# A change to a kernel

A Trainium2 kernel in raw Bass. Each change is traced through the code before it is run; then its result is given, and at the end why.

## The inputs

From the reference program:

~~~python
kernel_name = 'mk_seq_postln_d1_jaxref_r4_52b46f'
~~~

The reference program's inputs, by name, type and shape:

~~~text
L0_attn_x: float32 [4, 2048, 256]
L0_attn_Wq: float32 [256, 256]
L0_attn_bq: float32 [256]
L0_attn_Wk: float32 [256, 64]
L0_attn_bk: float32 [64]
L0_attn_Wv: float32 [256, 64]
L0_attn_bv: float32 [64]
L0_attn_Wo: float32 [256, 256]
L0_attn_bo: float32 [256]
L0_ffn_gate_w: float32 [32, 256]
L0_ffn_e_bias: float32 [32]
L0_ffn_up_w: float32 [32, 128, 256]
L0_ffn_down_w: float32 [32, 256, 128]
L0_ffn_shared_up_w: float32 [512, 256]
L0_ffn_shared_down_w: float32 [256, 512]
~~~

## The kernel

This version passes the check below. Parts that the changes do not touch are left out, as marked.

~~~python
import numpy as np
import concourse.bass as bass
from concourse import mybir
from concourse.alu_op_type import AluOpType as ALU
from contextlib import ExitStack
B, T, D = 4, 2048, 256
NH, NG, DH = 16, 4, 16
HPG = NH // NG
NE, FI, NSH = 32, 128, 512
NX = NE + NSH // FI
NGR, EPG, TOPG, TOPK = 8, 4, 4, 6
EPS = 1e-5
P = 128
C = D // P
NT = T // P
CH = 512
TPC = CH // P
NC = T // CH
QKV = D + 2 * NG * DH
QK = D + NG * DH
ROW = 64
M_ROW = 3 * DH
# ... lines 23 to 28 stand in the diff
    ACT = mybir.ActivationFunctionType
    AX = mybir.AxisListType
    ctx = ExitStack()
    with ctx:
        def sb(name, shape, dt, where=ctx):
            return where.enter_context(nc.sbuf_tensor(name, shape, dt))
        def pb(name, shape, dt, where):
            return where.enter_context(nc.psum_tensor(name, shape, dt))
        def sems(where, *names):
            return [where.enter_context(nc.semaphore(n)) for n in names]
        up_w = sb("up_w", [P, NX, C, 2, FI], f16)
        dn_w = sb("dn_w", [P, NX, 2 * D], f16)
        qkv_w = sb("qkv_w", [P, C, 2, QKV], f16)
        wo_w = sb("wo_w", [P, C, 2 * D], f16)
        gate_w = sb("gate_w", [P, C, 2, NE], f16)
        cos_t = sb("cos_t", [P, NT, DH], f32)
        sin_t = sb("sin_t", [P, NT, DH], f32)
        b_qkv = sb("b_qkv", [P, QKV], f32)
        b_o = sb("b_o", [P, D], f32)
        b_e = sb("b_e", [P, NE], f32)
        id32 = sb("id32", [P, P], f32)
        id16 = sb("id16", [P, P], f16)
        idb = sb("idb", [P, P], bf16)
        fut = sb("fut", [P, P], bf16)
        attn = sb("attn", [P, NT * D], f32)
        xhl = attn[:, :].bitcast(f16).rearrange("p (s c t) -> p s c t", s=2, c=C)
        def retire(names):
            numbers = [s.num for s in names]
            assert numbers == list(range(numbers[0], numbers[0] + len(numbers)))
            nc.all_engine_barrier(sems_to_clear=range(numbers[0], numbers[0] + len(numbers)))
        st = ExitStack()
        with st:
            w_stage = sb("w_stage", [P, 2 * NX * C * FI], f32, st)
            s_stage = sb("s_stage", [P, C * (QKV + D + NE)], f32, st)
            n_up = NX * C * FI
            qo, oo, go = 0, C * QKV, C * (QKV + D)
            s_const, s_wup, s_wdn, s_small, s_whi, s_wlo = S = sems(
# ... lines 66 to 80 left out
            def _(sp):
                sp.dma_start(s_stage[:, qo:oo], wqkv).then_inc(s_small, 16)
                sp.dma_start(s_stage[:, oo:go], wo).then_inc(s_small, 16)
                sp.dma_start(s_stage[:, go:go + C * NE], gate).then_inc(s_small, 16)
                sp.dma_start(w_stage[:, 0:n_up], up).then_inc(s_wup, 16)
                sp.dma_start(w_stage[:, n_up:2 * n_up], down).then_inc(s_wdn, 16)
                for dst, src in consts:
                    sp.dma_start(dst, src).then_inc(s_const, 16)
                sp.wait_ge(s_const, 16 * len(consts))
            @block.scalar
            def _(act):
                for s, src, scale, hi, _lo in splits:
                    act.wait_ge(s, 48 if s is s_small else 16)
                    nc.scalar.activation(hi, src, ACT.Copy, scale=scale).then_inc(s_whi, 1)
            @block.vector
            def _(dve):
                for n, (s, src, scale, hi, lo) in enumerate(splits):
                    dve.wait_ge(s_whi, n + 1)
                    nc.vector.scalar_tensor_tensor(out=lo, in0=src, scalar=scale, in1=hi,
                                                   op0=ALU.mult, op1=ALU.subtract).then_inc(s_wlo, 1)
                dve.wait_ge(s_wlo, len(splits))
            del block
            nblk = S
        retire(nblk)
        with nc.Fori(0, B) as b:
            qkv_ctx = ExitStack()
# ... lines 107 to 116 stand in the diff
                x1t = sb("x1t", [P, 2, C, T], f16, ffn_ctx)
                ct = sb("ct", [P, T], f16, ffn_ctx)
                sel_w = sb("sel_w", [P, NX, P], f16, ffn_ctx)
                route(nc, sb, pb, sems, retire, b, x, select, sel_w, attn, wo_w, b_o, gate_w, b_e, id32, id16, x1, x1t, ct)
                with nc.Fori(0, NC) as n:
                    experts(nc, sb, pb, sems, retire, b, n, up_w, dn_w, sel_w, x1, x1t, ct, out)
def w_v(ap, width):
    return ap.rearrange("p (c n) -> p c n", n=width)
def project(nc, sb, pb, sems, retire, b, xt, xhl, qkv_w, b_qkv, cos_t, sin_t, id16, qs, ks, vs):
    f32, f16 = mybir.dt.float32, mybir.dt.float16
    ACT = mybir.ActivationFunctionType
    ph = ExitStack()
    with ph:
        xs = [sb(f"xs{n}", [P, C, CH], f32, ph) for n in range(2)]
        qkv = [sb(f"qkv{n}", [P, QKV], f32, ph) for n in range(2)]
        rc = [sb(f"rc{n}", [P, QK], f32, ph) for n in range(2)]
        rs = [sb(f"rs{n}", [P, QK], f32, ph) for n in range(2)]
        rot = [sb(f"rot{n}", [P, QK], f32, ph) for n in range(2)]
        qt = [sb(f"qt{n}", [P, NH * ROW], f16, ph) for n in range(2)]
        kt = [sb(f"kt{n}", [P, NG * 2 * P], f16, ph) for n in range(2)]
# ... lines 137 to 149 stand in the diff
            return qt[n][:, :].rearrange("p (h r) -> p h r", r=ROW)
        def k_rows(n, par, at):
            return kt[n][:, :].rearrange("p (g c) -> p g c", g=NG)[:, :, par * (P + ROW) + at:par * (P + ROW) + at + DH]
        ph2 = ExitStack()
        with ph2:
            block = ph2.enter_context(nc.Block())
            @block.sync
            def _(sp):
                for c in range(NC):
                    if c >= 2:
                        sp.wait_ge(s_xlo, c - 1)
                    sp.dma_start(xs[c % 2][:, :, :], xt[bass.ds(b, 1), :, :, c * CH:(c + 1) * CH].rearrange("o p c t -> p (o c) t")
                                 ).then_inc(s_x[c % 2], 16)
            @block.tensor
            def _(pe):
                for s in range(NT + 2):
                    if s < NT:
                        i = s
                        pe.wait_ge(s_xlo, i // TPC + 1)
                        if i >= 2:
                            pe.wait_ge(s_qkv, i - 1)
                        n = 0
                        for c in range(C):
                            for xp, wp in ((0, 0), (0, 1), (1, 0)):
                                mm = nc.tensor.matmul(pj[i % 2][:, 0:QKV], xhl[:, xp, c, i * P:(i + 1) * P], qkv_w[:, c, wp, :],
                                                      start=(n == 0), stop=(n == 3 * C - 1))
                                n += 1
                        mm.then_inc(s_proj, 1)
                    if s >= 2:
                        i = s - 2
                        pe.wait_ge(s_lo, 2 * i + 2 * 1)
                        if i >= 2:
                            pe.wait_ge(s_tqe, i - 1)
                            pe.wait_ge(s_tke, i - 1)
                        for j in range(8):
                            nc.tensor.transpose(tq[i % 2][:, j * P:(j + 1) * P], qt[i % 2][:, j * P:(j + 1) * P], id16[:, :])
                        for j in range(8):
                            mm = nc.tensor.transpose(tk[i % 2][:, j * P:(j + 1) * P], kt[i % 2][:, j * P:(j + 1) * P], id16[:, :])
                        mm.then_inc(s_tr, 1)
            @block.gpsimd
            def _(pool):
                for n in range(2):
                    nc.gpsimd.memset(qt[n][:, :].bitcast(f32), 0.0)
                    nc.gpsimd.memset(kt[n][:, :].bitcast(f32), 0.0).then_inc(s_set, 1)
                pool.wait_ge(s_set, 2)
                for n in range(2):
                    for par in range(2):
# ... lines 197 to 203 stand in the diff
                        pool.wait_ge(s_rot, i - 1)
                    for o in range(2):
                        src = qkv[i % 2][:, 0:QK].rearrange("p (h d e) -> p h d e", e=2, d=DH // 2)[:, :, :, 1 - o]
                        dst = rs[i % 2][:, :].rearrange("p (h d e) -> p h d e", e=2, d=DH // 2)[:, :, :, o]
                        sn = sin_t[:, i:i + 1, :].rearrange("p o (d e) -> p o d e", e=2)[:, :, :, o].to_broadcast([P, NH + NG, DH // 2])
                        nc.gpsimd.tensor_tensor(dst, src, sn, ALU.mult).then_inc(s_rs, 1)
            @block.scalar
            def _(act):
                def split(c):
                    act.wait_ge(s_x[c % 2], 16 * (c // 2 + 1))
                    nc.scalar.activation(xhl[:, 0, :, c * CH:(c + 1) * CH], xs[c % 2][:, :, :], ACT.Copy).then_inc(s_xhi, 1)
                split(0)
                act.wait_ge(s_set, 6)
                for s in range(1, NT + 4):
                    if s % TPC == 2 and s // TPC + 1 < NC:
                        split(s // TPC + 1)
# ... lines 220 to 226 stand in the diff
                        qh = heads(rot[i % 2][:, 0:D])
                        kh = heads(rot[i % 2][:, D:QK])
                        nc.scalar.activation(q_rows(i % 2)[:, :, 0:DH], qh, ACT.Copy).then_inc(s_hi, 1)
                        nc.scalar.activation(q_rows(i % 2)[:, :, DH:2 * DH], qh, ACT.Copy).then_inc(s_hi, 1)
                        for par in range(2):
                            nc.scalar.activation(k_rows(i % 2, par, 0), kh, ACT.Copy).then_inc(s_hi, 1)
                            nc.scalar.activation(k_rows(i % 2, par, 2 * DH), kh, ACT.Copy).then_inc(s_hi, 1)
                    if s >= 4:
                        i = s - 4
                        act.wait_ge(s_tr, i + 1)
                        nc.scalar.activation(ksv[:, :, i * P:(i + 1) * P], tk[i % 2][:, :].rearrange("p (j t) -> p j t", t=P),
                                             ACT.Copy).then_inc(s_tke, 1)
            @block.vector
            def _(dve):
                def split(c):
                    dve.wait_ge(s_xhi, c + 1)
                    nc.vector.tensor_tensor(xhl[:, 1, :, c * CH:(c + 1) * CH], xs[c % 2][:, :, :],
                                            xhl[:, 0, :, c * CH:(c + 1) * CH], ALU.subtract).then_inc(s_xlo, 1)
                split(0)
                for s in range(NT + 4):
                    if s % TPC == 2 and s // TPC + 1 < NC:
                        split(s // TPC + 1)
                    if s < NT:
                        i = s
                        dve.wait_ge(s_proj, i + 1)
                        if i >= 2:
                            dve.wait_ge(s_v, i - 1)
                            dve.wait_ge(s_rs, 2 * (i - 1))
                        nc.vector.tensor_tensor(qkv[i % 2][:, :], pj[i % 2][:, 0:QKV], b_qkv[:, :], ALU.add).then_inc(s_qkv, 1)
                        dve.wait_ge(s_qkv, i + 1)
                        if i >= 2:
                            dve.wait_ge(s_rot, i - 1)
                        cs = cos_t[:, i:i + 1, :].to_broadcast([P, NH + NG, DH])
                        nc.vector.tensor_tensor(heads(rc[i % 2][:, :]), heads(qkv[i % 2][:, 0:QK]), cs, ALU.mult).then_inc(s_rc, 1)
                    if 1 <= s <= NT:
                        i = s - 1
                        dve.wait_ge(s_rs, 2 * (i + 1))
                        dve.wait_ge(s_rc, i + 1)
                        if i >= 2:
                            dve.wait_ge(s_hi, 6 * (i - 1))
                            dve.wait_ge(s_lo, 2 * (i - 1))
                        nc.vector.tensor_tensor(rot[i % 2][:, :], rc[i % 2][:, :], rs[i % 2][:, :], ALU.add).then_inc(s_rot, 1)
                    if 2 <= s < NT + 2:
                        i = s - 2
                        dve.wait_ge(s_hi, 6 * (i + 1))
                        nc.vector.tensor_tensor(q_rows(i % 2)[:, :, 2 * DH:3 * DH], heads(rot[i % 2][:, 0:D]),
                                                q_rows(i % 2)[:, :, 0:DH], ALU.subtract).then_inc(s_lo, 1)
                        kr = kt[i % 2][:, :].rearrange("p (g c) -> p g c", g=NG)
                        klo = bass.AP(kr.tensor, kr.offset + DH, [kr.ap[0], [2 * P, NG], [P + ROW, 2], [1, DH]])
                        khi = bass.AP(kr.tensor, kr.offset, [kr.ap[0], [2 * P, NG], [P + ROW, 2], [1, DH]])
                        kh = rot[i % 2][:, D:QK].rearrange("p (g o d) -> p g o d", g=NG, o=1).to_broadcast([P, NG, 2, DH])
                        nc.vector.tensor_tensor(klo, kh, khi, ALU.subtract).then_inc(s_lo, 1)
                    if s >= 4 - 1:
                        i = s - 3
                        if i < NT:
                            dve.wait_ge(s_tr, i + 1)
# ... lines 283 to 519 stand in the diff
    dve.wait_ge(s_st, n + 1)
    nc.vector.bn_aggr(mv, st).then_inc(s_mv, 1)
    dve.wait_ge(s_sd, n + 1)
    nc.vector.reciprocal(rstd, sd).then_inc(s_rs, 1)
    dve.wait_ge(s_rs, n + 1)
def route(nc, sb, pb, sems, retire, b, x, select, sel_w, attn, wo_w, b_o, gate_w, b_e, id32, id16, x1, x1t, ct):
    f32, f16 = mybir.dt.float32, mybir.dt.float16
    ACT = mybir.ActivationFunctionType
    AX = mybir.AxisListType
    ph = ExitStack()
    with ph:
        xin = sb("xin", [P, NT, D], f32, ph)
        ah = [sb(f"ah{n}", [P, D], f16, ph) for n in range(2)]
        al = [sb(f"al{n}", [P, D], f16, ph) for n in range(2)]
        y0 = [sb(f"y0{n}", [P, D], f32, ph) for n in range(2)]
# ... lines 535 to 560 left out
        (s_x, s_xb, s_at, s_ah, s_al, s_w, s_y0, s_y1, s_st, s_mv, s_sd, s_eps, s_rs, s_n, s_xt, s_xh, s_xl, s_lg, s_sig, s_r, s_c0, s_ct, s_cte, s_sel) = S = sems(
# ... lines 562 to 565 left out
        with ph2:
            block = ph2.enter_context(nc.Block())
            @block.sync
            def _(sp):
                sp.dma_start(xin[:, :, :], x[bass.ds(b, 1), :, :].rearrange("o (i p) c -> p (o i) c", p=P)).then_inc(s_x, 16)
                sp.dma_start(sel_w[:, :, :], select).then_inc(s_sel, 16)
                sp.wait_ge(s_sel, 16)
            @block.gpsimd
            def _(pool):
# ... lines 575 to 582 left out
            def _(pe):
                for s in range(NT + 4):
                    if s < NT:
# ... lines 586 to 588 left out
                        for c in range(C):
                            mm = nc.tensor.transpose(ap_[i % 2][:, c * P:(c + 1) * P], attn[:, i * D + c * P:i * D + (c + 1) * P], id32[:, :])
                        mm.then_inc(s_at, 1)
                    if 1 <= s <= NT:
# ... lines 593 to 598 left out
                        for c in range(C):
                            mm = nc.tensor.matmul(wp_[i % 2][:, 0:D], al[i % 2][:, c * P:(c + 1) * P], wo_w[:, c, 0:D],
                                                  start=False, stop=(c == C - 1))
                        mm.then_inc(s_w, 1)
                    if 3 <= s < NT + 3:
# ... lines 604 to 607 left out
                        for c in range(C):
                            mm = nc.tensor.transpose(xp_[i % 2][:, c * P:(c + 1) * P], x1[:, i * D + c * P:i * D + (c + 1) * P], id32[:, :])
                        mm.then_inc(s_xt, 1)
                    if s >= 4:
# ... lines 612 to 614 left out
                        for c in range(C):
                            for xh, wh in ((0, 0), (0, 1), (1, 0)):
                                mm = nc.tensor.matmul(lg[:, i * NE:(i + 1) * NE], x1t[:, xh, c, i * P:(i + 1) * P], gate_w[:, c, wh, :],
                                                      start=(n == 0), stop=(n == 3 * C - 1))
                                n += 1
                        mm.then_inc(s_lg, 1)
                for half in range(2):
# ... lines 622 to 624 left out
                    for n in range(8):
                        mm = nc.tensor.transpose(cp[:, n * P:(n + 1) * P], cst[:, half * 8 + n, :], id16[:, :])
                    mm.then_inc(s_lg, 1)
            @block.scalar
            def _(act):
                for s in range(NT + 4):
                    if s < NT:
# ... lines 632 to 635 left out
                        nc.scalar.activation(ah[i % 2][:, :], ap_[i % 2][:, 0:D], ACT.Copy).then_inc(s_ah, 1)
                    if 2 <= s < NT + 2:
# ... lines 638 to 641 left out
                        if i >= 2:
                            act.wait_ge(s_rs, i - 1)
                        nc.scalar.activation(sd[i % 2][:, :], mv[i % 2][:, 1:2], ACT.Sqrt, bias=eps[:, :]).then_inc(s_sd, 1)
                    if 3 <= s < NT + 3:
                        i = s - 3
                        act.wait_ge(s_xt, i + 1)
                        nc.scalar.activation(x1t[:, 0, :, i * P:(i + 1) * P], xp_[i % 2][:, 0:D].rearrange("p (c t) -> p c t", c=C),
                                             ACT.Copy).then_inc(s_xh, 1)
# ... lines 650 to 652 left out
                for half in range(2):
                    act.wait_ge(s_lg, NT + half + 1)
                    nc.scalar.activation(ct[:, half * 1024:(half + 1) * 1024], cp[:, :], ACT.Copy).then_inc(s_cte, 1)
            @block.vector
            def _(dve):
# ... lines 658 to 682 left out
                done = [0]
# ... lines 684 to 732 left out
def experts(nc, sb, pb, sems, retire, b, n, up_w, dn_w, sel_w, x1, x1t, ct, out):
    f32, f16 = mybir.dt.float32, mybir.dt.float16
    ACT = mybir.ActivationFunctionType
    NB = 3
    ph = ExitStack()
    with ph:
# ... lines 739 to 755 left out
        (s_z, s_r, s_r2, s_cb, s_h, s_hi, s_lo, s_dn, s_t0, s_t1, s_t2, s_st, s_mv, s_sd, s_eps, s_rs, s_n, s_out) = S = sems(
            ph, "e_z", "e_r", "e_r2", "e_cb", "e_h", "e_hi", "e_lo", "e_dn", "e_t0", "e_t1", "e_t2", "e_st", "e_mv", "e_sd", "e_epsd", "e_rs",
            "e_n", "e_out")
# ... lines 759 to 763 left out
        with ph2:
            block = ph2.enter_context(nc.Block())
            @block.tensor
            def _(pe):
                for s in range(NX + 2):
                    if s < NX:
# ... lines 770 to 773 left out
                        for c in range(C):
                            for xh, wh in ((0, 0), (1, 0), (0, 1)):
                                mm = nc.tensor.matmul(z[e % 2][:, :], up_w[:, e, c, wh, :], x1t[:, xh, c, cols],
                                                      start=(k == 0), stop=(k == 3 * C - 1))
                                k += 1
                        mm.then_inc(s_z, 1)
# ... lines 780 to 782 left out
                    if s >= 2:
                        e = s - 2
                        pe.wait_ge(s_lo, e + 1)
                        for k in range(TPC):
                            nc.tensor.matmul(o[k][:, :], hh[e % NB][:, k * P:(k + 1) * P], dn_w[:, e, :], start=(e == 0), stop=False)
                            mm = nc.tensor.matmul(o[k][:, 0:D], hl[e % NB][:, k * P:(k + 1) * P], dn_w[:, e, 0:D],
                                                  start=False, stop=(e == NX - 1))
                        mm.then_inc(s_dn, 1)
            @block.scalar
            def _(act):
                for s in range(NX + 1):
# ... lines 794 to 799 left out
                    if s >= 1:
# ... lines 801 to 804 left out
                        nc.scalar.activation(hh[e % NB][:, :], h[e % NB][:, :], ACT.Copy).then_inc(s_hi, 1)
                act.wait_ge(s_dn, NX)
                for k in range(TPC):
                    nc.scalar.activation(t0[k][:, :], o[k][:, D:2 * D], ACT.Copy, scale=un).then_inc(s_t0, 1)
                act.wait_ge(s_eps, 1)
                for k in range(TPC):
                    act.wait_ge(s_mv, k + 1)
                    if k >= 2:
                        act.wait_ge(s_rs, k - 1)
                    nc.scalar.activation(sd[k % 2][:, :], mv[k % 2][:, 1:2], ACT.Sqrt, bias=eps[:, :]).then_inc(s_sd, 1)
            @block.gpsimd
            def _(pool):
                nc.gpsimd.memset(eps[:, :], EPS).then_inc(s_eps, 1)
                for e in range(NX):
# ... lines 819 to 821 left out
                    nc.gpsimd.tensor_tensor(r2[e % NB][:, :], r[e % NB][:, :], r[e % NB][:, :], ALU.mult).then_inc(s_r2, 1)
            @block.vector
            def _(dve):
                for s in range(NX + 1):
                    if s < NX:
# ... lines 827 to 829 left out
                        if e >= NB:
                            dve.wait_ge(s_lo, e - NB + 1)
                        nc.vector.tensor_tensor(h[e % NB][:, :], r2[e % NB][:, :], cb[e % 2][:, :], ALU.mult).then_inc(s_h, 1)
                    if s >= 1:
                        e = s - 1
                        dve.wait_ge(s_hi, e + 1)
                        if e >= NB:
                            dve.wait_ge(s_dn, e - NB + 1)
                        nc.vector.tensor_tensor(hl[e % NB][:, :], h[e % NB][:, :], hh[e % NB][:, :], ALU.subtract).then_inc(s_lo, 1)
                for k in range(TPC):
# ... lines 840 to 842 left out
                    nc.vector.scalar_tensor_tensor(out=t1[k % 2][:, :], in0=o[k][:, 0:D], scalar=un, in1=t0[k][:, :],
                                                   op0=ALU.mult, op1=ALU.add).then_inc(s_t1, 1)
# ... lines 845 to 847 left out
                    nc.vector.tensor_tensor(t2[k % 2][:, :], t1[k % 2][:, :], x1[:, bass.ds(n * (TPC * D) + k * D, D)], ALU.add).then_inc(s_t2, 1)
                    dve.wait_ge(s_t2, k + 1)
                    norm_steps(nc, dve, t2[k % 2][:, :], st[k % 2][:, :], mv[k % 2][:, :], sd[k % 2][:, :], rstd[k % 2][:, :], s_st, s_mv, s_sd, s_rs, k)
                    nc.vector.tensor_scalar(yo[:, k, :], t2[k % 2][:, :], mv[k % 2][:, 0:1], rstd[k % 2][:, :],
                                            ALU.subtract, ALU.mult).then_inc(s_n, 1)
            @block.sync
            def _(sp):
                for k in range(TPC):
                    sp.wait_ge(s_n, k + 1)
                    sp.dma_start(outv[:, bass.ds(b * NT + n * TPC + k, 1), :], yo[:, k:k + 1, :]).then_inc(s_out, 16)
                sp.wait_ge(s_out, 16 * TPC)
        retire(S)
def kernel(**inputs):
# ... lines 861 to 864 left out
    def rows(w):
        return w.reshape(C, P, -1).transpose(1, 0, 2)
# ... lines 867 to 870 left out
    arrays = {
        "x": a["attn_x"],
        "xt": a["attn_x"].reshape(B, T, C, P).transpose(0, 3, 2, 1),
        "wqkv": rows(np.concatenate([a["attn_Wq"], a["attn_Wk"], a["attn_Wv"]], axis=1)),
        "bqkv": every(np.concatenate([a["attn_bq"], a["attn_bk"], a["attn_bv"]])),
        "wo": rows(a["attn_Wo"]),
        "bo": every(a["attn_bo"]),
        "gate": rows(a["ffn_gate_w"].T),
# ... lines 879 to 882 left out
    pos = np.arange(T, dtype=np.float32)[:, None]
    freq = np.exp(-(np.arange(0, DH, 2, dtype=np.float32) / DH) * np.log(np.float32(10000.0)))
    angle = pos * freq
    cos = np.repeat(np.cos(angle), 2, axis=1)
    sin = np.stack([-np.sin(angle), np.sin(angle)], axis=-1).reshape(T, DH)
    tiles = lambda t: t.reshape(NT, P, DH).transpose(1, 0, 2).astype(np.float32)
    select = np.zeros((P, NX, P), np.float16)
    for e in range(NX):
        select[e, e] = select[NX + e, e] = 1.0
    arrays |= {
        "rope_cos": tiles(cos), "rope_sin": tiles(sin),
        "eye32": np.eye(P, dtype=np.float32), "eye16": np.eye(P, dtype=np.float16), "eyeb": np.eye(P, dtype=ml_dtypes.bfloat16),
        "future": np.where(np.arange(P)[None, :] > np.arange(P)[:, None], -1e30, 0.0).astype(ml_dtypes.bfloat16),
        "select": select,
    }
    nc = _bacc.Bacc("TRN2", target_bir_lowering=False, num_devices=1)
    aps = {}
    for name, v in arrays.items():
# ... lines 901 to 905 stand in the diff
~~~

## The check

Each version is built for the chip and then run in the instruction-level simulator with its race detector on. The run must end, and the outputs must be finite and agree with the reference within bounds. A version can fail by a data race, a semaphore race, a deadlock, NaN or inf, wrong values, a read of memory that it has not written, or a refusal by the build. The simulator fills memory that was never written with NaN and refuses most reads of bytes that still belong to an earlier tile.

## Change 1, to the kernel above

~~~diff
--- before.py
+++ after.py
@@ -23,6 +23,7 @@
 M_ONE = 64.0
 W_UP, W_DN, W_GATE, H_SCALE = 64.0, 64.0, 16.0, 16.0
 BIG = 3.0e38
+AHEAD = (32, 56, 104, 160)
 def layer(nc, x, xt, wqkv, bqkv, wo, bo, gate, ebias, up, down, rope_cos, rope_sin,
           eye32, eye16, eyeb, future, select, out):
     f32, f16, bf16 = mybir.dt.float32, mybir.dt.float16, mybir.dt.bfloat16
@@ -107,10 +108,9 @@
             with qkv_ctx:
                 qs = sb("qs", [P, (NH // 2) * T], f16, qkv_ctx)
                 ks = sb("ks", [P, 2 * NG * T], f16, qkv_ctx)
-                vs = sb("vs", [P, NT, NG * 32], f32, qkv_ctx)
+                vs = sb("vs", [P, NT, NG * DH], f32, qkv_ctx)
                 project(nc, sb, pb, sems, retire, b, xt, xhl, qkv_w, b_qkv, cos_t, sin_t, id16, qs, ks, vs)
-                with nc.Fori(0, NG) as g:
-                    attend(nc, sb, pb, sems, retire, g, qs, ks, vs, attn, id32, id16, idb, fut)
+                attend(nc, sb, pb, sems, retire, qs, ks, vs, attn, id32, id16, idb, fut)
             ffn_ctx = ExitStack()
             with ffn_ctx:
                 x1 = sb("x1", [P, NT * D], f32, ffn_ctx)
@@ -137,13 +137,12 @@
         pj = [pb(f"pj{n}", [P, 512], f32, ph) for n in range(2)]
         tq = [pb(f"tq{n}", [P, 1024], f16, ph) for n in range(2)]
         tk = [pb(f"tk{n}", [P, 1024], f16, ph) for n in range(2)]
-        (s_x0, s_x1, s_xhi, s_xlo, s_proj, s_qkv, s_rc, s_rs, s_rot, s_hi, s_v, s_lo, s_tr, s_tqe, s_tke, s_one, s_set) = S = sems(
+        (s_x0, s_x1, s_xhi, s_xlo, s_proj, s_qkv, s_rc, s_rs, s_rot, s_hi, s_v, s_lo, s_tr, s_tqe, s_tke, s_set) = S = sems(
             ph, "p_x0", "p_x1", "p_xhi", "p_xlo", "p_proj", "p_qkv", "p_rc", "p_rs", "p_rot", "p_hi", "p_v", "p_lo",
-            "p_tr", "p_tqe", "p_tke", "p_one", "p_set")
+            "p_tr", "p_tqe", "p_tke", "p_set")
         s_x = [s_x0, s_x1]
         qsv = qs[:, :].rearrange("p (j t) -> p j t", t=T)
         ksv = ks[:, :].rearrange("p (j t) -> p j t", t=T)
-        vsv = vs[:, :, :].rearrange("p i (g c) -> p i g c", c=32)
         def heads(ap):
             return ap.rearrange("p (h d) -> p h d", d=DH)
         def q_rows(n):
@@ -197,7 +196,6 @@
                         at = par * (P + ROW) + M_ROW
                         ones = kt[n][:, :].rearrange("p (g c) -> p g c", g=NG)[:, :, at:at + 2]
                         nc.gpsimd.memset(ones, M_ONE).then_inc(s_set, 1)
-                nc.gpsimd.memset(vsv[:, :, :, DH:32], 1.0).then_inc(s_one, 1)
                 for i in range(NT):
                     pool.wait_ge(s_qkv, i + 1)
                     if i >= 2:
@@ -220,7 +218,7 @@
                     if s - 1 < NT:
                         i = s - 1
                         act.wait_ge(s_qkv, i + 1)
-                        nc.scalar.activation(vsv[:, i, :, 0:DH], heads(qkv[i % 2][:, QK:QKV]), ACT.Copy).then_inc(s_v, 1)
+                        nc.scalar.activation(vs[:, i, :], qkv[i % 2][:, QK:QKV], ACT.Copy).then_inc(s_v, 1)
                         act.wait_ge(s_rot, i + 1)
                         if i >= 2:
                             act.wait_ge(s_tr, i - 1)
@@ -283,237 +281,265 @@
                             nc.vector.tensor_copy(qsv[:, :, i * P:(i + 1) * P],
                                                   tq[i % 2][:, :].rearrange("p (j t) -> p j t", t=P)).then_inc(s_tqe, 1)
         retire(S)
-def attend(nc, sb, pb, sems, retire, g, qs, ks, vs, attn, id32, id16, idb, fut):
+def attend(nc, sb, pb, sems, retire, qs, ks, vs, attn, id32, id16, idb, fut):
     f32, f16 = mybir.dt.float32, mybir.dt.float16
     ACT = mybir.ActivationFunctionType
     AX = mybir.AxisListType
-    NP = 3
-    units, blocks = [], []
+    NP, NSC = 4, 4
+    units, done = [], []
     for J in range(NC):
-        u = []
         for tt in range(TPC):
             width = (J * TPC + tt + 1) * P
-            pieces = [(0, min(width, 1024))] + ([(1024, width - 1024)] if width > 1024 else [])
             for h in range(HPG):
-                for n, (c0, w) in enumerate(pieces):
-                    u.append((tt, h, n, c0, w, n == len(pieces) - 1))
-        units.append(u)
-        blocks.append(TPC * (J + 1))
-    def share(J, j):
-        if J + 1 >= NC:
-            return []
-        steps = max(1, blocks[J] - 2)
-        u = units[J + 1]
-        return u[len(u) * min(j, steps) // steps:len(u) * min(j + 1, steps) // steps]
+                for n in range(-(-width // CH)):
+                    w = min(CH, width - n * CH)
+                    units.append((J, tt, h, n, n * CH, w, n * CH + w == width))
+        done.append(len(units))
+    NU = len(units)
+    steps = [(J, j) for J in range(NC) for j in range(TPC * (J + 1))]
+    NK = len(steps)
+    at_start = [AHEAD[0], AHEAD[1], AHEAD[2], AHEAD[3], NU + AHEAD[0]]
+    assert all(at_start[J] >= done[J] for J in range(NC))
+    def unit_plan():
+        plan = []
+        for k, (J, j) in enumerate(steps):
+            a, z, n = at_start[J], at_start[J + 1], TPC * (J + 1)
+            if j == n - 1 and z in done:
+                lo = hi = z
+            else:
+                m = n - 1 if z in done else n
+                lo, hi = a + (z - a) * j // m, a + (z - a) * (j + 1) // m
+            plan.append((list(range(lo, hi)), [c for c in range(2 * NC) if lo < done[c % NC] + NU * (c // NC) <= hi]))
+        return plan
+    plan = unit_plan()
+    first = at_start[0]
+    first_rows = [c for c in range(NC) if done[c] <= first]
+    n_first = len(first_rows)
+    assert sum(len(u) for u, _ in plan) == NU
     ph = ExitStack()
     with ph:
         pt = [sb(f"pt{n}", [P, HPG, CH], f32, ph) for n in range(NP)]
         vg = sb("vg", [P, NT, 32], f32, ph)
-        mxp = [sb(f"mxp{n}", [P, 2, TPC * HPG], f32, ph) for n in range(2)]
+        mxp = [sb(f"mxp{n}", [P, NC, TPC * HPG], f32, ph) for n in range(2)]
         mrow = [sb(f"mrow{n}", [P, TPC * HPG, 2], f16, ph) for n in range(2)]
+        mcol = [sb(f"mcol{n}", [P, TPC * HPG], f32, ph) for n in range(2)]
         mt = [sb(f"mt{n}", [2 * HPG, CH], f16, ph) for n in range(2)]
-        ot = [sb(f"ot{n}", [P, CH], f32, ph) for n in range(2)]
-        rec = [sb(f"rec{n}", [P, TPC, HPG], f32, ph) for n in range(2)]
-        mx = [pb(f"mx{n}", [P, 1024], f32, ph) for n in range(2)]
-        sc = [pb(f"sc{n}", [P, CH], f32, ph) for n in range(2)]
+        ot = sb("ot", [P, CH], f32, ph)
+        rec = sb("rec", [P, TPC, HPG], f32, ph)
+        mx = [pb(f"mx{n}", [P, CH], f32, ph) for n in range(2)]
+        sc = [pb(f"sc{n}", [P, CH], f32, ph) for n in range(NSC)]
         pv = pb("pv", [P, CH], f32, ph)
         misc = pb("misc", [P, 1024], f16, ph)
         misc32 = misc[:, :].bitcast(f32)
-        (s_mx, s_red, s_mrow, s_comb, s_mhi, s_mt, s_mte, s_m, s_sc, s_ex, s_msk, s_pv, s_oe, s_otr, s_on, s_rec, s_vg) = S = sems(
-            ph, "a_mx", "a_red", "a_mrow", "a_comb", "a_mhi", "a_mt", "a_mte", "a_m", "a_sc", "a_ex", "a_msk", "a_pv",
-            "a_oe", "a_otr", "a_on", "a_rec", "a_vg")
-        n_two = [0, 0, 1, 2]
+        (s_mx, s_red, s_comb, s_mhi, s_mrow, s_mt, s_mte, s_m, s_sc, s_ex, s_msk, s_pv, s_oe, s_otr, s_on, s_rec, s_vg, s_one) = S = sems(
+            ph, "a_mx", "a_red", "a_comb", "a_mhi", "a_mrow", "a_mt", "a_mte", "a_m", "a_sc", "a_ex", "a_msk", "a_pv",
+            "a_oe", "a_otr", "a_on", "a_rec", "a_vg", "a_one")
+        RED0, EX0, PV0 = len(mx), NSC, NP
         at = attn[:, :].rearrange("p (i c) -> p i c", c=D)
+        def buf(c):
+            return c % 2
         ph2 = ExitStack()
         with ph2:
             block = ph2.enter_context(nc.Block())
             @block.sync
             def _(sp):
-                for J in range(NC):
-                    sp.wait_ge(s_mte, J + 1)
+                def send(g, J, c):
+                    sp.wait_ge(s_mte, c + 1)
                     for par in range(2):
                         for q in range(2):
                             r = (par * 2 + q) * 2
-                            sp.dma_start(qs[ROW * par + M_ROW:ROW * par + M_ROW + 2, bass.ds(g * (2 * T) + q * T + J * CH, CH)],
+                            sp.dma_start(qs[ROW * par + M_ROW:ROW * par + M_ROW + 2, bass.ds(g * (2 * T) + (q * T + J * CH), CH)],
                                          mt[J % 2][r:r + 2, :]).then_inc(s_m, 16)
-                sp.wait_ge(s_m, 64 * NC)
+                with sp.Fori(0, NG) as g:
+                    for J in range(NC):
+                        send(g, J, g * NC + J)
+                sp.wait_ge(s_m, 64 * NC * NG)
             @block.tensor
             def _(pe):
-                n_mx, u_sc, n_pv, n_diag = [0], [0], [0], [0]
-                def maximum(J, unit):
-                    tt, h, _n, c0, w, last = unit
-                    k = n_mx[0]
-                    if k >= 2:
-                        pe.wait_ge(s_red, k - 1)
-                    lhsT = qs[:, bass.ds(g * (2 * T) + (h // 2) * T + (J * TPC + tt) * P, P)]
-                    for c in range(0, w, CH):
-                        cw = min(CH, w - c)
-                        diag = last and c + cw == w
-                        mm = nc.tensor.matmul(mx[k % 2][:, c:c + cw], lhsT,
-                                              ks[:, bass.ds(g * (2 * T) + (h % 2) * T + c0 + c, cw)], start=True, stop=not diag)
-                        if diag:
-                            mm = nc.tensor.matmul(mx[k % 2][:, w - P:w], idb[:, :], fut[:, :], start=False, stop=True)
+                def maximum(g, n):
+                    J, tt, h, _n, c0, w, last = units[n % NU]
+                    pe.wait_ge(s_red, g * NU + (n + 1))
+                    off = (n // NU) * 2 * T
+                    out = mx[n % 2]
+                    mm = nc.tensor.matmul(out[:, 0:w], qs[:, bass.ds(g * (2 * T) + (off + (h // 2) * T + (J * TPC + tt) * P), P)],
+                                          ks[:, bass.ds(g * (2 * T) + (off + (h % 2) * T + c0), w)], start=True, stop=not last)
+                    if last:
+                        mm = nc.tensor.matmul(out[:, w - P:w], idb[:, :], fut[:, :], start=False, stop=True)
                     mm.then_inc(s_mx, 1)
-                    n_mx[0] += 1
-                def maximum_rows(J):
-                    pe.wait_ge(s_mrow, J + 1)
-                    if J >= 1:
-                        pe.wait_ge(s_mte, J)
-                    if J >= 2:
-                        pe.wait_ge(s_on, J - 1)
+                def maximum_rows(g, c, n_out):
+                    pe.wait_ge(s_mrow, g * NC + (c + 1))
+                    pe.wait_ge(s_mte, g * NC + c)
+                    pe.wait_ge(s_on, g * NC + n_out)
                     for tt in range(TPC):
                         mm = nc.tensor.transpose(misc[0:2 * HPG, tt * P:(tt + 1) * P],
-                                                 mrow[J % 2][:, tt * HPG:(tt + 1) * HPG, :].rearrange("p a b -> p (a b)"), id16[:, :])
+                                                 mrow[buf(c)][:, tt * HPG:(tt + 1) * HPG, :].rearrange("p a b -> p (a b)"), id16[:, :])
                     mm.then_inc(s_mt, 1)
-                def scores(J, j, h):
+                def scores(g, k, h):
+                    J, j = steps[k]
                     r = max(0, j - TPC * J) * P
-                    u = u_sc[0]
-                    if u >= 2:
-                        pe.wait_ge(s_ex, u - 1)
-                    nc.tensor.matmul(sc[u % 2][:, 0:CH - r], ks[:, bass.ds(g * (2 * T) + (h % 2) * T + j * P, P)],
-                                     qs[:, bass.ds(g * (2 * T) + (h // 2) * T + J * CH + r, CH - r)],
+                    u = HPG * k + h
+                    pe.wait_ge(s_ex, g * (HPG * NK) + (u + 1))
+                    nc.tensor.matmul(sc[u % NSC][:, 0:CH - r], ks[:, bass.ds(g * (2 * T) + ((h % 2) * T + j * P), P)],
+                                     qs[:, bass.ds(g * (2 * T) + ((h // 2) * T + J * CH + r), CH - r)],
                                      start=True, stop=True).then_inc(s_sc, 1)
-                    u_sc[0] += 1
-                def values(J, j):
-                    k = n_pv[0]
+                def values(g, k):
+                    J, j = steps[k]
                     r = max(0, j - TPC * J) * P
                     if j >= TPC * J:
-                        n_diag[0] += 1
-                        pe.wait_ge(s_msk, n_diag[0])
+                        pe.wait_ge(s_msk, g * (NC * TPC) + (J * TPC + j - TPC * J + 1))
                     else:
-                        pe.wait_ge(s_ex, 4 * (k + 1))
-                    if j == 0 and J >= 1:
-                        pe.wait_ge(s_oe, J)
+                        pe.wait_ge(s_ex, g * (HPG * NK) + (EX0 + HPG * (k + 1)))
+                    if j == 0:
+                        pe.wait_ge(s_oe, g * NC + J)
                     for h in range(HPG):
                         mm = nc.tensor.matmul(pv[32 * h:32 * h + 32, r:CH], vg[:, j, :], pt[k % NP][:, h, r:CH],
-                                              start=(j == 0), stop=(j == blocks[J] - 1), tile_position=(0, 32 * h))
+                                              start=(j == 0), stop=(j == TPC * (J + 1) - 1), tile_position=(0, 32 * h))
                     mm.then_inc(s_pv, 1)
-                    n_pv[0] += 1
-                def outputs(J):
-                    pe.wait_ge(s_oe, J + 1)
-                    pe.wait_ge(s_mte, min(J + 2, NC))
-                    if J >= 1:
-                        pe.wait_ge(s_on, J)
+                def outputs(g, J, n_rows):
+                    pe.wait_ge(s_oe, g * NC + (J + 1))
+                    pe.wait_ge(s_mte, g * NC + n_rows)
+                    pe.wait_ge(s_on, g * NC + J)
                     for tt in range(TPC):
-                        mm = nc.tensor.transpose(misc32[:, tt * P:(tt + 1) * P], ot[J % 2][:, tt * P:(tt + 1) * P], id32[:, :])
+                        mm = nc.tensor.transpose(misc32[:, tt * P:(tt + 1) * P], ot[:, tt * P:(tt + 1) * P], id32[:, :])
                     mm.then_inc(s_otr, 1)
-                for unit in units[0]:
-                    maximum(0, unit)
-                maximum_rows(0)
-                pe.wait_ge(s_vg, 1)
-                before = None
-                for J in range(NC):
-                    pe.wait_ge(s_m, 64 * (J + 1))
-                    for j in range(blocks[J]):
-                        scores(J, j, 0)
-                        scores(J, j, 1)
-                        if before is not None:
-                            values(*before)
-                        before = (J, j)
-                        scores(J, j, 2)
-                        scores(J, j, 3)
-                        for unit in share(J, j):
-                            maximum(J + 1, unit)
-                        if j == blocks[J] - 2 and J + 1 < NC:
-                            maximum_rows(J + 1)
+                def group(g, more):
+                    rows, n_rows, n_out = [], n_first, 0
+                    for k, (J, j) in enumerate(steps):
+                        if j == 0:
+                            pe.wait_ge(s_m, g * (64 * NC) + 64 * (J + 1))
+                        if k == 0:
+                            pe.wait_ge(s_vg, g + 1)
+                        scores(g, k, 0)
+                        scores(g, k, 1)
+                        if k > 0:
+                            values(g, k - 1)
+                        scores(g, k, 2)
+                        scores(g, k, 3)
+                        for c in rows:
+                            maximum_rows(g, c, n_out)
+                            n_rows += 1
+                        us, rows = plan[k]
+                        if not more:
+                            us, rows = [n for n in us if n < NU], [c for c in rows if c < NC]
+                        for n in us:
+                            maximum(g, n)
                         if j == 1 and J >= 1:
-                            outputs(J - 1)
-                values(*before)
-                outputs(NC - 1)
+                            outputs(g, J - 1, n_rows)
+                            n_out += 1
+                    values(g, NK - 1)
+                    for c in rows:
+                        maximum_rows(g, c, n_out)
+                        n_rows += 1
+                    outputs(g, NC - 1, n_rows)
+                pe.sem_inc(s_pv, PV0)
+                for n in range(first):
+                    maximum(0, n)
+                for c in first_rows:
+                    maximum_rows(0, c, 0)
+                with pe.Fori(0, NG - 1) as g:
+                    group(g, True)
+                group(NG - 1, False)
             @block.scalar
             def _(act):
-                k = 0
-                def rows_out(J):
-                    act.wait_ge(s_mt, J + 1)
-                    if J >= 2:
-                        act.wait_ge(s_m, 64 * (J - 1))
-                    nc.scalar.activation(mt[J % 2][:, :], misc[0:2 * HPG, 0:CH], ACT.Copy).then_inc(s_mte, 1)
-                def output_out(J, k):
-                    act.wait_ge(s_pv, k)
-                    if J >= 2:
-                        act.wait_ge(s_otr, J - 1)
-                    nc.scalar.activation(ot[J % 2][:, :], pv[:, :], ACT.Copy).then_inc(s_oe, 1)
-                rows_out(0)
-                for J in range(NC):
-                    for j in range(blocks[J]):
+                def rows_out(g, c):
+                    act.wait_ge(s_mt, g * NC + (c + 1))
+                    if c >= 2:
+                        act.wait_ge(s_m, g * (64 * NC) + 64 * (c - 1))
+                    nc.scalar.activation(mt[buf(c)][:, :], misc[0:2 * HPG, 0:CH], ACT.Copy).then_inc(s_mte, 1)
+                def output_out(g, J):
+                    act.wait_ge(s_pv, g * NK + (PV0 + TPC * (J + 1) * (J + 2) // 2))
+                    act.wait_ge(s_otr, g * NC + J)
+                    nc.scalar.activation(ot[:, :], pv[:, :], ACT.Copy).then_inc(s_oe, 1)
+                def group(g, more):
+                    rows = []
+                    for k, (J, j) in enumerate(steps):
                         r = max(0, j - TPC * J) * P
-                        if k >= NP:
-                            act.wait_ge(s_pv, k - NP + 1)
+                        act.wait_ge(s_pv, g * NK + (k + 1))
                         for h in range(HPG):
-                            u = 4 * k + h
-                            act.wait_ge(s_sc, u + 1)
-                            nc.scalar.activation(pt[k % NP][:, h, r:CH], sc[u % 2][:, 0:CH - r], ACT.Exp,
+                            u = HPG * k + h
+                            act.wait_ge(s_sc, g * (HPG * NK) + (u + 1))
+                            nc.scalar.activation(pt[k % NP][:, h, r:CH], sc[u % NSC][:, 0:CH - r], ACT.Exp,
                                                  scale=DH ** -0.5).then_inc(s_ex, 1)
                             if h == 1 and j == 0 and J >= 1:
-                                output_out(J - 1, k)
-                        k += 1
-                        if j == blocks[J] - 2 and J + 1 < NC:
-                            rows_out(J + 1)
-                output_out(NC - 1, k)
+                                output_out(g, J - 1)
+                        for c in rows:
+                            rows_out(g, c)
+                        rows = [c for c in plan[k][1] if more or c < NC]
+                    for c in rows:
+                        rows_out(g, c)
+                    output_out(g, NC - 1)
+                act.sem_inc(s_ex, EX0)
+                for c in first_rows:
+                    rows_out(0, c)
+                with act.Fori(0, NG - 1) as g:
+                    group(g, True)
+                group(NG - 1, False)
             @block.gpsimd
             def _(pool):
-                vv = vs[:, :, :]
-                nc.gpsimd.tensor_copy(vg[:, :, :], vs[:, :, bass.ds(g * 32, 32)]).then_inc(s_vg, 1)
-                k = 0
-                for J in range(NC):
-                    for j in range(blocks[J]):
+                nc.gpsimd.memset(vg[:, :, DH:32], 1.0).then_inc(s_one, 1)
+                with pool.Fori(0, NG) as g:
+                    pool.wait_ge(s_pv, g * NK + PV0)
+                    nc.gpsimd.tensor_copy(vg[:, :, 0:DH], vs[:, :, bass.ds(g * DH, DH)]).then_inc(s_vg, 1)
+                    for k, (J, j) in enumerate(steps):
                         if j >= TPC * J:
                             r = (j - TPC * J) * P
-                            pool.wait_ge(s_ex, 4 * (k + 1))
+                            pool.wait_ge(s_ex, g * (HPG * NK) + (EX0 + HPG * (k + 1)))
                             dg = pt[k % NP][:, :, r:r + P]
                             nc.gpsimd.affine_select(out=dg, in_=dg, compare_op=ALU.is_ge, fill=0.0, base=0,
                                                     pattern=[[0, HPG], [1, P]], channel_multiplier=-1).then_inc(s_msk, 1)
-                        k += 1
             @block.vector
             def _(dve):
-                n_red = [0]
-                def reduce(J, unit):
-                    tt, h, n, _c0, w, _last = unit
-                    k = n_red[0]
-                    dve.wait_ge(s_mx, k + 1)
-                    if J >= 2:
-                        dve.wait_ge(s_mrow, J - 1)
+                def reduce(g, n):
+                    J, tt, h, piece, _c0, w, _last = units[n % NU]
+                    c = J + NC * (n // NU)
+                    dve.wait_ge(s_mx, g * NU + (n + 1))
+                    if c >= 2:
+                        dve.wait_ge(s_mrow, g * NC + (c - 1))
                     col = tt * HPG + (h % 2) * 2 + h // 2
-                    nc.vector.reduce_max(mxp[J % 2][:, n, col:col + 1], mx[k % 2][:, 0:w], AX.X).then_inc(s_red, 1)
-                    n_red[0] += 1
-                def rows(J):
-                    dve.wait_ge(s_red, n_red[0])
-                    m = mxp[J % 2][:, 0, :]
-                    if len(units[J]) > TPC * HPG:
-                        c = len(units[J]) // HPG - TPC
-                        a = (TPC - c) * HPG
-                        nc.vector.tensor_tensor(mxp[J % 2][:, 0, a:], mxp[J % 2][:, 0, a:], mxp[J % 2][:, 1, a:],
-                                                ALU.max).then_inc(s_comb, 1)
-                        dve.wait_ge(s_comb, n_two[J])
-                    if J >= 2:
-                        dve.wait_ge(s_mt, J - 1)
-                    nc.vector.tensor_scalar(mrow[J % 2][:, :, 0], m, -1.0 / M_ONE, None, ALU.mult).then_inc(s_mhi, 1)
-                    dve.wait_ge(s_mhi, J + 1)
-                    nc.vector.scalar_tensor_tensor(out=mrow[J % 2][:, :, 1], in0=m, scalar=-1.0 / M_ONE, in1=mrow[J % 2][:, :, 0],
+                    nc.vector.reduce_max(mxp[J % 2][:, piece, col:col + 1], mx[n % 2][:, 0:w], AX.X).then_inc(s_red, 1)
+                def rows(g, c):
+                    J = c % NC
+                    dve.wait_ge(s_red, g * NU + (RED0 + NU * (c // NC) + done[J]))
+                    if c >= 2:
+                        dve.wait_ge(s_mrow, g * NC + (c - 1))
+                        dve.wait_ge(s_mt, g * NC + (c - 1))
+                    m = mcol[J % 2]
+                    nc.vector.reduce_max(m[:, :], mxp[J % 2][:, 0:J + 1, :].rearrange("p n c -> p c n"), AX.X).then_inc(s_comb, 1)
+                    dve.wait_ge(s_comb, g * NC + (c + 1))
+                    nc.vector.tensor_scalar(mrow[J % 2][:, :, 0], m[:, :], -1.0 / M_ONE, None, ALU.mult).then_inc(s_mhi, 1)
+                    dve.wait_ge(s_mhi, g * NC + (c + 1))
+                    nc.vector.scalar_tensor_tensor(out=mrow[J % 2][:, :, 1], in0=m[:, :], scalar=-1.0 / M_ONE, in1=mrow[J % 2][:, :, 0],
                                                    op0=ALU.mult, op1=ALU.subtract).then_inc(s_mrow, 1)
-                def divide(J):
-                    dve.wait_ge(s_otr, J + 1)
-                    if J >= 2:
-                        dve.wait_ge(s_on, J - 1)
+                def divide(g, J):
+                    dve.wait_ge(s_otr, g * NC + (J + 1))
+                    dve.wait_ge(s_on, g * NC + J)
                     o = misc32.rearrange("p (t h c) -> p t h c", h=HPG, c=32)
-                    nc.vector.reciprocal(rec[J % 2][:, :, :], o[:, :, :, DH]).then_inc(s_rec, 1)
-                    dve.wait_ge(s_rec, J + 1)
+                    nc.vector.reciprocal(rec[:, :, :], o[:, :, :, DH]).then_inc(s_rec, 1)
+                    dve.wait_ge(s_rec, g * NC + (J + 1))
                     dst = at[:, J * TPC:(J + 1) * TPC, bass.ds(g * (HPG * DH), HPG * DH)].rearrange("p t (h d) -> p t h d", d=DH)
                     nc.vector.tensor_tensor(dst, o[:, :, :, 0:DH],
-                                            rec[J % 2][:, :, :].rearrange("p t (h o) -> p t h o", o=1).to_broadcast([P, TPC, HPG, DH]),
+                                            rec[:, :, :].rearrange("p t (h o) -> p t h o", o=1).to_broadcast([P, TPC, HPG, DH]),
                                             ALU.mult).then_inc(s_on, 1)
-                for unit in units[0]:
-                    reduce(0, unit)
-                rows(0)
-                for J in range(NC):
-                    for j in range(blocks[J]):
-                        for unit in share(J, j):
-                            reduce(J + 1, unit)
-                        if j == blocks[J] - 2 and J + 1 < NC:
-                            rows(J + 1)
+                def group(g, more):
+                    for k, (J, j) in enumerate(steps):
+                        us, rs = plan[k]
+                        for n in us:
+                            if more or n < NU:
+                                reduce(g, n)
+                        for c in rs:
+                            if more or c < NC:
+                                rows(g, c)
                         if j == 1 and J >= 1:
-                            divide(J - 1)
-                divide(NC - 1)
+                            divide(g, J - 1)
+                    divide(g, NC - 1)
+                dve.sem_inc(s_red, RED0)
+                for n in range(first):
+                    reduce(0, n)
+                for c in first_rows:
+                    rows(0, c)
+                with dve.Fori(0, NG - 1) as g:
+                    group(g, True)
+                group(NG - 1, False)
         retire(S)
 def norm_steps(nc, dve, y, st, mv, sd, rstd, s_st, s_mv, s_sd, s_rs, n):
     nc.vector.bn_stats(st, y).then_inc(s_st, 1)
@@ -901,5 +927,6 @@
         arrays[name] = v = np.ascontiguousarray(v)
         aps[name] = nc.dram_tensor(name, v.shape, mybir.dt.from_np(v.dtype), kind="ExternalInput").ap()
     aps["out"] = nc.dram_tensor("out", (B, T, D), mybir.dt.float32, kind="ExternalOutput").ap()
+    nc.disable_value_cache = True
     layer(nc, **aps)
     return _run(nc, [arrays], core_ids=[0]).results[0]["out"]
~~~

### Trace

1. The hunks, in order.
 - `AHEAD = (32, 56, 104, 160)` is added.
 - In `layer`, `vs` shrinks from 32 to `DH` columns per group, and the all-engine loop over `g` goes.
 - In `project`, `s_one` and the ones memset go, and the `s_v` activation writes `vs[:, i, :]`.
 - In `attend`: a new unit list and plan; `pt` 4, `mxp` `[P, NC, 16]`, new `mcol`, single `ot` and `rec`; PSUM `mx` 2, `sc` 4, `pv`, `misc`; 18 semaphores; per-engine `Fori` over groups, with a peeled last group on PE, ACT and DVE.
 - In the builder, `nc.disable_value_cache = True`.

2. The plan. Units per J are 16, 32, 48, 64, so `done` = [16, 48, 96, 160] and NU = 160; NK = 4+8+12+16 = 40. `at_start` = [32, 56, 104, 160, 192], so the assertion holds.
 - J=0 takes 6 units a step, and row c=1 (48) falls at j=2.
 - J=1 takes 6 a step, and c=2 (96) lies in 92..98 at j=6.
 - J=2: 160 is in `done`, so m=11; c=3 falls at j=10 and j=11 is empty.
 - J=3 takes 2 a step, and c=4 (176) falls at j=7.
 - The sum is 24+48+56+32 = 160, so the other assertion holds. `first_rows` = [0]. c=4 of one group is c=0 of the next, and units 160..191 are the next group's 0..31.

3. Space, since `pt` grows.
 - Persistent: 36864·2 + 3072 + 2048 + 256 + 2048 + 1536 + 1024 + 128 + 512 + 768 + 16384 = 101504 bytes.
 - `qs`, `ks`, `vs`: 32768 + 32768 + 4096, giving 171136.
 - `attend`: `pt` 32768, `vg` 2048, `mxp` 512, `mrow` 128, `mcol` 128, `mt` 2048, `ot` 2048, `rec` 64, giving 210880.
 - The Trainium skill's SBUF page leaves about 208 KiB, so about 2,000 bytes remain. Every size is a multiple of 64.
 - PSUM: 2+4+1+1 = 8 banks, exactly full. It fits, narrowly.

4. Semaphore tuples. `attend` unpacks 18 names from 18 strings, in matching order; `project` unpacks 16 from 16. The remaining `s_set` count is 2+4 = 6, still what `act.wait_ge(s_set, 6)` asks. Nothing printed still uses the removed `s_one` of `project` or `vsv`.

5. Does anything order the ones in `vg`? `memset(vg[:, :, DH:32], 1.0).then_inc(s_one, 1)` has no waiter; PE waits `s_vg, g + 1`. The copy that raises `s_vg` follows the memset on Pool. The skill's TensorE page calls GPSIMD strict FIFO per Q7, and each core serves the same 16 partitions in both instructions. The copy's completion on all eight cores therefore follows the memset on all eight. The two writes touch disjoint columns. For g=1 the copy waits `s_pv >= 44`: PV0 plus all 40 value steps of group 0. Closed.

6. Biased counters.
 - `s_red` starts at 2. Unit n waits n+1, so reduce n-2 is done and `mx[n % 2]` is free. NU is even, so slots agree across groups.
 - `s_ex` starts at 4. Score u waits u+1, so exp u-4 is done; `sc[u % 4]` agrees, 160 being divisible by 4. Off the diagonal `values` waits 4 + 4(k+1), all exps of step k; on the diagonal Pool waits that before its mask.
 - `s_pv` starts at 4. Exp step k waits k+1, so values k-4 have read `pt[k % 4]`; 40 is divisible by 4.
 - Each bias is raised by the engine that later raises the same counter, before its first instruction there. Closed.

7. Can shared `s_m` be satisfied by a later DMA? Scores of J wait `g*256 + 64*(J+1)`. The next send needs `s_mte`, hence `maximum_rows(c+1)`, which PE issues at J=0 j=3, J=1 j=7, J=2 j=11 and J=3 j=8. All are after PE's own wait for that J. No two row sends are in flight together before the wait is met. The last wait, 1024, is 4·4·64.

8. `qs` rows M_ROW. The maxima need those rows zero until J's units are read. `rows` waits `RED0 + NU*(c//NC) + done[J]`, so every unit of J has been read before `mt` exists and the DMA starts. Later units read other columns. For n ≥ 160, `off` = 2T selects the next group, and SP's next trip writes exactly that group's J=0. Closed.

9. `mxp`, `mcol`, `mrow`, `mt` reuse.
 - All units of J have J+1 pieces, so `mxp[..][:, 0:J+1, :]` is fully written.
 - c=5 units (176..191) write `mxp[1]` after `s_mrow >= 4g+4`, that is after c=3.
 - `rows(c=1)` in g ≥ 1 skips its wait; are the previous c=3 transposes done reading `mrow[1]`? They precede `outputs(2)` on PE, and DVE waited `s_otr` in `divide(2)`. PE matmuls complete in program order per the skill's TensorE page.
 - `rows_out(c=1)` skips `s_m`, but its `s_mt` follows PE's wait for the new J=0, which is later than the previous c=3 send. For c=4 the wait is 256g+192, covering c=2.

10. `misc`, shared by PE, ACT and DVE. `maximum_rows` waits `s_mte >= 4g+c` and `s_on >= 4g+n_out`; at c=1, 2, 3, 4 `n_out` is 0, 1, 2, 3. `outputs` waits `s_mte` for `n_rows`: 2 at J=1, 3 at J=2, 4 at J=3, then 5 at the end of a looping group and 4 in the peeled one. Every reader is finished before PE writes the bank, and ACT and DVE never hold it together.

11. `pv` and single `ot`. `output_out(J)` waits `PV0 + 4(J+1)(J+2)/2` = 4 + (4, 12, 24, 40), then `s_otr >= 4g+J`. `values` at j=0 waits `s_oe >= 4g+J`. All correct across a group boundary. `divide` reuses `rec` after `s_on >= 4g+J`. The mask wait `16g + 4J + (j-4J) + 1` matches Pool's 16 per group.

12. Is there a cycle? At J=1 j=0, PE issues scores 0, 1, then values of the last step; ACT does exps 0, 1, then `output_out(0)`, which those values satisfy. PE's scores 2, 3 need only older exps. At j=1 DVE reduces the same units PE issues before `outputs(0)`, then divides. At group end DVE sits in `divide(3)` until `outputs(3)`, which needs ACT, the last values with Pool's mask, and `divide(2)`, already done. Pool's copy needs `s_pv`, raised before PE waits `s_vg`. No cycle appears.

13. New operands. `reduce_max` into `mcol` reads SBUF; `divide` has one PSUM input; Pool touches only SBUF. The accumulating `fut` matmul keeps `start=False` in the bank its own opener cleared. `pv` head groups sit in separate quadrants. Register-valued waits and the engine `Fori` depend on the builder, whose body is not printed; disabling the value cache avoids stale cached values.

14. Weighing. The riskiest access is `rows(c=1)` overwriting `mrow[1]` without its own wait, closed by `dve.wait_ge(s_otr, g * NC + (J + 1))` in the preceding `divide`. Remaining risk is the space margin of about 2,000 bytes and the builder's handling of expressions. The forecast is a pass.

Verdict before the run: it passes the check (chance of passing: 83 in 100).

### Result

The version passed the check.

## Why change 1 passed

A near version deadlocked:

~~~text
DeadlockException: Deadlock detected!
simulate(): machine quiescent with 7 timeline(s) still parked — deadlock:
  Core 0: SP waits for ACT, ACT waits for PE, PE waits for SP.
  The program has branches, so an instruction said to be still to come may never run.
  Core 0: SP is stuck at I-18251 (FusedRegOps, just before kernel.py:347): a_mte (Sem128) is 3 and must be >= 4. ACT I-9919 (Activation, kernel.py:444) adds 1 on each pass of its loop, and ACT is stuck in that loop at I-10668; 7 more instructions would add to it.
[cut]
~~~

From that version to this one:

~~~diff
--- before.py
+++ after.py
@@ -305,5 +305,9 @@
         for k, (J, j) in enumerate(steps):
             a, z, n = at_start[J], at_start[J + 1], TPC * (J + 1)
-            lo, hi = a + (z - a) * j // n, a + (z - a) * (j + 1) // n
+            if j == n - 1 and z in done:
+                lo = hi = z
+            else:
+                m = n - 1 if z in done else n
+                lo, hi = a + (z - a) * j // m, a + (z - a) * (j + 1) // m
             plan.append((list(range(lo, hi)), [c for c in range(2 * NC) if lo < done[c % NC] + NU * (c // NC) <= hi]))
         return plan
~~~

The risky place is the handoff of the last maxima rows from J=2 to J=3. `group` puts off `maximum_rows` by one step, since `rows` is set from `plan[k]` and used at the next k. At each `j == 0`, PE first runs `pe.wait_ge(s_m, g * (64 * NC) + 64 * (J + 1))`. Within a group, the rows that raise `s_m` must therefore be planned before the last step of the previous J.

Only J=2 is exposed: its end, 160, equals `done[3]`. In the near version its 56 units run over 12 steps, the last taking units 155 to 159 and so ending at 160, so c=3 falls at j=11 and is due at J=3, j=0. There PE waits for `s_m` of 256 before reaching it.

The message shows SP at `a_mte` 3 needing 4, which is c=3 of g=0. ACT adds that count only after the transposes. It is likely parked on scores PE has not issued; the message says only that ACT waits for PE.

Here `if j == n - 1 and z in done:` empties j=11, and m=11 puts c=3 at j=10. Its transposes are issued at j=11, ahead of J=3's wait. The other ends, 56, 104 and 192, are not in `done`. The rule comes from the code, and the message confirms it.

On a chip. No chip run of this version is shown, and a pass in the simulator leaves that open.

The trace in hindsight. The forecast was right. Steps 2 and 7 hold the deciding facts: c=3 is planned at j=10 and transposed at J=2, j=11. Step 7 used them to show that row sends do not overlap, and step 12's cycle search never set the `s_m` wait at `j == 0` against the put-off rows. Step 14 named `mrow[1]` instead, which is not where the near version broke. Step 13 left engine `Fori` and register-valued waits to the unprinted builder; the pass settles that doubt and the margin of about 2,000 bytes for the build and simulator only.

To carry over. When a static plan puts off a producer step by one trip, check at each phase boundary that the put-off work is issued before the same engine's wait that depends on it, above all where a planned end equals a completion count.
